# A change to a kernel

A Trainium2 kernel in Tile. Each change is traced through the code before it is run; then its result is given, and at the end why.

## The inputs

From the reference program:

~~~python
kernel_name = 'mk_conv_preact_d1_conv_nchw128_9bf02f'
def setup_inputs(seed: int = 0):
    np.random.seed(seed)
    _w = jnp.asarray
    def _rec_inputs():
        import jax
        import jax.numpy as jnp
        _gk = jax.random.key(seed)
        x = -0.000296 + 1 * jax.random.normal(jax.random.fold_in(_gk, 1), (160, 128, 32, 32), jnp.float32)
        return x
    x = _rec_inputs()
    def _L0_conv_setup():
        import jax, jax.numpy as jnp
        import numpy as np
        N = 5
        IN_CH = 128
        OUT_CH = 128
        K = 3
        STRIDE = 1
        PAD = 1
        RES_DENOS = (3.0, 5.0)
        def _ste_floor(v):
            return v + jax.lax.stop_gradient(jnp.floor(v) - v)
        key = jax.random.key(seed)
        kx, ku = jax.random.split(key)
        D = IN_CH * OUT_CH * K * K
        x = jax.random.normal(kx, (160, IN_CH, 32, 32), dtype=jnp.float32)
        U = jax.random.normal(ku, (N, D), dtype=jnp.float32) * jnp.sqrt(2.0 / D).astype(jnp.float32)
        return {'x': x, 'U': U}
    _L0_conv_all = _L0_conv_setup()
    _L0_conv_in = {k: v for k, v in _L0_conv_all.items() if k in ('U', )}
    del _L0_conv_all
    return {
        "x": x,
        "L0_conv_U": _L0_conv_in["U"],
    }
~~~

## The kernel

This version passes the check below.

~~~python
from contextlib import ExitStack
import concourse.bass as bass
import concourse.tile as tile
from concourse import mybir
from concourse._compat import with_exitstack
from concourse.masks import make_identity
F32 = mybir.dt.float32
I32 = mybir.dt.int32
MM = mybir.dt.float16
ALU = mybir.AluOpType
ACTF = mybir.ActivationFunctionType
AX = mybir.AxisListType
PSUM = bass.MemoryType.PSUM
N_SETS = 5
GROUP = 4
TAPS = 9
ROW = 3
EPS = 1e-5
NB = 4
SCALE = 512.0
WIDEST = 128.0
ROUND = 12582912.0
class Steps:
    def __init__(self, nc, pool):
        self.nc = nc
        self.pool = pool
        self.s2z = self.col("s2z")
        self.far = self.col("fari", I32)
    def col(self, tag, dt=F32):
        return self.pool.tile([self.nc.NUM_PARTITIONS, 1], dt, tag=tag, name=tag)
    def from_range(self, extg):
        nc, col = self.nc, self.col
        def divide_exact(tag, a, m):
            q0, rem, q1 = col(tag + "q0"), col(tag + "rem"), col(tag)
            nc.vector.tensor_scalar_mul(q0, a, 1.0 / m)
            nc.vector.scalar_tensor_tensor(rem, q0, -(m - 1.0), a, ALU.mult, ALU.add)
            nc.vector.tensor_sub(rem, rem, q0)
            nc.vector.scalar_tensor_tensor(q1, rem, 1.0 / m, q0, ALU.mult, ALU.add)
            return q1
        def parts(tag, s):
            r, nr, hi, lo = col(tag + "r"), col(tag + "nr"), col(tag + "hi"), col(tag + "lo")
            nc.vector.reciprocal(r, s)
            nc.vector.tensor_scalar_mul(nr, r, -1.0)
            nc.vector.tensor_single_scalar(
                hi.bitcast(I32), s.bitcast(I32), -4096, op=ALU.bitwise_and
            )
            nc.vector.tensor_sub(lo, s, hi)
            return r, nr, hi, lo
        span = col("span")
        nc.vector.tensor_add(span, extg[:, 0:1], extg[:, 1:2])
        self.s1 = divide_exact("s1", span, 3.0)
        self.parts1 = parts("s1", self.s1)
        self.s2 = divide_exact("s2", self.s1, 5.0)
        self.parts2 = parts("s2", self.s2)
        nc.vector.tensor_scalar_mul(self.s2z, self.s2, 1.0 / SCALE)
        big, far = col("big"), col("far")
        nc.vector.tensor_reduce(big, extg, AX.X, ALU.max)
        nc.vector.scalar_tensor_tensor(far, span, WIDEST, big, ALU.mult, ALU.is_lt)
        nc.vector.tensor_copy(self.far, far)
    def floor_div(self, k, v, n, t, parts):
        nc = self.nc
        r, nr, hi, lo = parts
        yield nc.vector.tensor_scalar(n, v, r, ROUND, ALU.mult, ALU.add)
        yield nc.vector.tensor_scalar_add(n, n, -ROUND)
        yield nc.vector.scalar_tensor_tensor(t, n, hi, v, ALU.mult, ALU.subtract)
        yield nc.vector.scalar_tensor_tensor(t, n, lo, t, ALU.mult, ALU.add)
        yield nc.vector.scalar_tensor_tensor(t, t, nr, n, ALU.mult, ALU.add)
        yield nc.vector.tensor_tensor(t, t, n, ALU.is_lt)
        yield nc.vector.tensor_sub(k, n, t)
    def quantise(self, pool, un, name, combine):
        nc = self.nc
        nn, tt, k1, k2, v1, rest = (
            pool.tile(list(un.shape), F32, tag=tag, name=f"{tag}_{name}")
            for tag in ("nn", "tt", "k1", "k2", "v1", "rest")
        )
        yield from self.floor_div(k1, un, nn, tt, self.parts1)
        yield nc.vector.tensor_scalar_mul(v1, k1, self.s1)
        yield nc.vector.tensor_sub(rest, un, v1)
        yield from self.floor_div(k2, rest, nn, tt, self.parts2)
        yield combine(k1, k2, v1)
def run(steps):
    for _ in steps:
        pass
def group_mean_matrix(nc, pool):
    P = nc.NUM_PARTITIONS
    gavg = pool.tile([P, P // GROUP, GROUP], F32, tag="gavg", name="gavg")
    nc.gpsimd.memset(gavg, 1.0 / GROUP)
    nc.gpsimd.affine_select(
        out=gavg, in_=gavg, compare_op=ALU.is_ge, fill=0.0, base=0,
        pattern=[[-GROUP, P // GROUP], [0, GROUP]], channel_multiplier=1,
    )
    nc.gpsimd.affine_select(
        out=gavg, in_=gavg, compare_op=ALU.is_ge, fill=0.0, base=GROUP - 1,
        pattern=[[GROUP, P // GROUP], [0, GROUP]], channel_multiplier=-1,
    )
    return gavg.rearrange("p g k -> p (g k)")
class Statistics:
    def __init__(self, nc, small, psum, gavg, mhalf, nb, scale, name):
        self.nc, self.small, self.psum, self.gavg, self.mhalf = nc, small, psum, gavg, mhalf
        self.nb, self.scale, self.name = nb, scale, name
        self.mv = self.tile("mv", [nb, 2])
    def tile(self, tag, shape):
        return self.small.tile(
            [self.nc.NUM_PARTITIONS, *shape], F32, tag=tag, name=f"{tag}{self.name}"
        )
    def image(self, j, image):
        half = image.shape[1] // 2
        st = self.small.tile(
            [self.nc.NUM_PARTITIONS, 2, 6], F32, tag="st", name=f"st{self.name}_{j}"
        )
        for h in range(2):
            self.nc.vector.bn_stats(st[:, h, :], image[:, h * half : (h + 1) * half])
        self.nc.vector.bn_aggr(self.mv[:, j, :], st)
    def means(self):
        self.pg = self.psum.tile(
            [self.nc.NUM_PARTITIONS, 2, self.nb], F32, tag="pg", name=f"pg{self.name}"
        )
        self.nc.tensor.matmul(
            self.pg[:, 0, :], self.gavg, self.mv[:, :, 0], start=True, stop=True
        )
    def deviations(self):
        nc, mv = self.nc, self.mv
        self.gm = self.tile("gm", [self.nb])
        nc.vector.tensor_copy(self.gm, self.pg[:, 0, :])
        self.dv = self.tile("dv", [self.nb])
        nc.vector.tensor_sub(self.dv, mv[:, :, 0], self.gm)
        nc.vector.tensor_mul(self.dv, self.dv, self.dv)
        nc.vector.tensor_add(self.dv, self.dv, mv[:, :, 1])
    def variances(self):
        self.nc.tensor.matmul(self.pg[:, 1, :], self.gavg, self.dv, start=True, stop=True)
    def scales(self):
        nc = self.nc
        ve = self.tile("ve", [self.nb])
        nc.vector.tensor_scalar_add(ve, self.pg[:, 1, :], EPS)
        self.rstd = self.tile("rstd", [self.nb])
        nc.gpsimd.tensor_tensor(self.rstd, ve, self.mhalf[:, : self.nb], ALU.pow)
        if self.scale != 1.0:
            nc.gpsimd.tensor_scalar_mul(self.rstd, self.rstd, self.scale)
def general_path(tc, keep, steps, x, u, out):
    nc = tc.nc
    IMGS, C, H, W = x.shape
    P = nc.NUM_PARTITIONS
    xv = x.rearrange("(b n) c h w -> n c b (h w)", n=N_SETS)
    ov = out.rearrange("(b n) c h w -> n c b (h w)", n=N_SETS)
    uv = u.rearrange("n (o i k) -> n o i k", o=C, k=TAPS)
    far = nc.values_load(steps.far[0:1, 0:1], min_val=0, max_val=1)
    with tc.If(far > 0), ExitStack() as ctx:
        one = ctx.enter_context(tc.tile_pool(name="g_one", bufs=1))
        psum = ctx.enter_context(tc.tile_pool(name="g_psum", bufs=1, space=PSUM))
        ident = one.tile([P, P], F32, tag="ident", name="g_ident")
        make_identity(nc, ident)
        gavg = group_mean_matrix(nc, one)
        mhalf = one.tile([P, 1], F32, tag="mhalf", name="g_mhalf")
        nc.gpsimd.memset(mhalf, -0.5)
        pad = one.tile([P, H + 2, W + 2], F32, tag="pad", name="g_pad")
        nc.gpsimd.memset(pad, 0.0)
        for n in range(N_SETS):
            un = one.tile([P, C, TAPS], F32, tag="u", name=f"g_u{n}")
            nc.sync.dma_start(un, uv[n])
            wn = one.tile([P, C, TAPS], F32, tag="w", name=f"g_w{n}")
            def combine(k1, k2, v1, wn=wn):
                return nc.vector.scalar_tensor_tensor(
                    wn, k2, steps.s2, v1, ALU.mult, ALU.add
                )
            run(steps.quantise(one, un, f"g{n}", combine))
            wt = one.tile([P, TAPS, C], F32, tag="wt", name=f"g_wt{n}")
            for k in range(TAPS):
                pt = psum.tile([P, C], F32, tag="pt", name=f"g_pt{n}_{k}")
                nc.tensor.transpose(pt, wn[:, :, k], ident)
                nc.scalar.copy(wt[:, k, :], pt)
            with tc.For_i(0, IMGS // N_SETS, 1) as b:
                xt = one.tile([P, H * W], F32, tag="xt", name=f"g_xt{n}")
                nc.sync.dma_start(xt, xv[n, :, bass.ds(b, 1), :])
                stats = Statistics(nc, one, psum, gavg, mhalf, 1, 1.0, f"g{n}")
                stats.image(0, xt)
                stats.means()
                stats.deviations()
                stats.variances()
                stats.scales()
                nc.vector.tensor_scalar(
                    pad[:, 1 : H + 1, 1 : W + 1],
                    xt.rearrange("p (h w) -> p h w", w=W),
                    stats.gm, stats.rstd, ALU.subtract, ALU.mult,
                )
                pc = psum.tile([P, 2, H * W // 2], F32, tag="pc", name=f"g_pc{n}")
                for tap in range(TAPS):
                    kh, kw = divmod(tap, 3)
                    for h in range(2):
                        r0 = h * (H // 2) + kh
                        nc.tensor.matmul(
                            pc[:, h, :].rearrange("p (h w) -> p h w", w=W),
                            wt[:, tap, :],
                            pad[:, r0 : r0 + H // 2, kw : kw + W],
                            start=(tap == 0),
                            stop=(tap == TAPS - 1),
                        )
                xh = xt.rearrange("p (h f) -> p h f", h=2)
                nc.vector.tensor_add(xh, xh, pc)
                nc.sync.dma_start(ov[n, :, bass.ds(b, 1), :], xt)
class Main:
    LEAD = 2
    STAT_LEAD = 12
    LOAD_LEAD = 16
    FIRST = 3
    ROWS = ((4, 3, 5), (1, 0, 2), (7, 6, 8))
    def __init__(self, tc, ctx, keep, x, u, out):
        nc = self.nc = tc.nc
        self.imgs, C, self.H, self.W = x.shape
        P = self.P = nc.NUM_PARTITIONS
        assert C == P and self.H * self.W == 1024
        self.per_set = self.imgs // N_SETS
        self.xv = x.rearrange("(b n) c h w -> n c b (h w)", n=N_SETS)
        self.ov = out.rearrange("(b n) c h w -> n c b (h w)", n=N_SETS)
        self.uv = u.rearrange("n (o i k) -> n o i k", o=C, k=TAPS)
        def pool(name, bufs, **kw):
            return ctx.enter_context(tc.tile_pool(name=name, bufs=bufs, **kw))
        self.const = pool("const", 1)
        self.qpool = pool("quant", 2)
        self.xpool = pool("x", 7)
        self.zpool = pool("z", 3)
        self.parts = pool("parts", 6)
        self.small = pool("small", 3)
        self.st_small = pool("st_small", 4)
        self.ps_conv = pool("ps_conv", 3, space=PSUM)
        self.ps_stat = pool("ps_stat", 1, space=PSUM)
        self.ps_tr = pool("ps_tr", 1, space=PSUM)
        self.steps = Steps(nc, keep)
        self.chunks, self.pairs, self.pcs, self.wts = {}, {}, {}, {}
        cuts = [0, 2, 4, 8, 12, *range(16, self.imgs + 1, 8)]
        self.groups = [range(a, b) for a, b in zip(cuts, cuts[1:])]
        self.group_of = {i: k for k, g in enumerate(self.groups) for i in g}
        self.stats = {}
    def place(self, i):
        return divmod(i, self.per_set)
    def load(self, c, single=False):
        xt = self.xpool.tile([self.P, NB, 1024], F32, tag="xt", name=f"xt{c}")
        self.chunks[c] = xt
        n, b = self.place(c * NB)
        if not single:
            self.nc.sync.dma_start(xt, self.xv[n, :, b : b + NB, :])
            return
        for j in range(NB):
            self.nc.sync.dma_start(xt[:, j, :], self.xv[n, :, b + j, :])
    def image(self, i):
        return self.chunks[i // NB][:, i % NB, :]
    def weight_range(self, us):
        nc, P = self.nc, self.P
        ext = self.const.tile([P, 2, N_SETS], F32, tag="ext", name="ext")
        for n in range(N_SETS):
            nc.vector.tensor_reduce(ext[:, 0, n : n + 1], us[n], AX.XY, ALU.max)
            nc.vector.tensor_reduce(
                ext[:, 1, n : n + 1], us[n], AX.XY, ALU.min, negate=True
            )
        ext1 = self.const.tile([P, 2], F32, tag="ext1", name="ext1")
        nc.vector.tensor_reduce(ext1, ext, AX.X, ALU.max)
        return ext1
    def over_partitions(self, ext1, ident):
        nc, P = self.nc, self.P
        rows = self.ps_tr.tile([1, 2, P], F32, tag="pt", name="rows")
        for k in range(2):
            nc.tensor.transpose(rows[:, k, :], ext1[:, k : k + 1], ident)
        yield
        top = self.const.tile([1, 2], F32, tag="top", name="top")
        nc.vector.tensor_reduce(top, rows, AX.X, ALU.max)
        ones = self.const.tile([1, P], F32, tag="ones", name="ones")
        nc.vector.memset(ones, 1.0)
        spread = self.ps_tr.tile([P, 2], F32, tag="pt", name="spread")
        nc.tensor.matmul(spread, ones, top, start=True, stop=True)
        yield
        extg = self.const.tile([P, 2], F32, tag="extg", name="extg")
        nc.vector.tensor_copy(extg, spread)
        self.steps.from_range(extg)
    def make_row(self, n, row):
        nc, P = self.nc, self.P
        m = self.qpool.tile([P, P, ROW], MM, tag="m", name=f"m{n}_{row}")
        def combine(k1, k2, v1):
            return nc.vector.scalar_tensor_tensor(m, k1, 5.0, k2, ALU.mult, ALU.add)
        un = self.us[n][:, :, ROW * row : ROW * row + ROW]
        yield from self.steps.quantise(self.qpool, un, f"{n}_{row}", combine)
        pt = self.ps_tr.tile([P, ROW, P], MM, tag="pt", name=f"pt{n}_{row}")
        for k in range(ROW):
            nc.tensor.transpose(pt[:, k, :], m[:, :, k], self.ident)
        wt = self.const.tile([P, ROW, P], MM, tag=f"wt{n}_{row}", name=f"wt{n}_{row}")
        nc.scalar.copy(wt, pt)
        self.wts[n, row] = wt
    def measure(self, i):
        k = self.group_of[i]
        g = self.groups[k]
        if i == g.start:
            self.stats[k] = Statistics(
                self.nc, self.small, self.ps_stat, self.gavg, self.mhalf, len(g), SCALE, k
            )
        self.stats[k].image(i - g.start, self.image(i))
    def normalise(self, i):
        nc = self.nc
        st = self.stats[self.group_of[i]]
        j = i - self.groups[self.group_of[i]].start
        z = self.zpool.tile([self.P, 1024], F32, tag="z", name=f"z{i}")
        nc.vector.tensor_scalar(
            z, self.image(i), st.gm[:, j : j + 1], st.rstd[:, j : j + 1],
            ALU.subtract, ALU.mult,
        )
        hi, lo = (
            self.parts.tile([self.P, self.H, self.W], MM, tag=t, name=f"{t}{i}")
            for t in ("hi", "lo")
        )
        nc.scalar.copy(hi.rearrange("p h w -> p (h w)"), z)
        self.pairs[i] = (hi, lo, z)
    def remainder(self, i):
        hi, lo, z = self.pairs[i]
        hi_flat, lo_flat = (t.rearrange("p h w -> p (h w)") for t in (hi, lo))
        self.nc.vector.tensor_sub(lo_flat, z, hi_flat)
    def conv(self, i, row, halves=(0, 1)):
        nc, H, W = self.nc, self.H, self.W
        n, _ = self.place(i)
        if i not in self.pcs:
            self.pcs[i] = self.ps_conv.tile([self.P, 2, 512], F32, tag="pc", name=f"pc{i}")
        pc = self.pcs[i].rearrange("p a (h w) -> p a h w", w=W)
        first, final = self.ROWS[0][0], self.ROWS[-1][-1]
        for tap in self.ROWS[row]:
            dh, dw = tap // 3 - 1, tap % 3 - 1
            c0, c1 = max(0, -dw), W - max(0, dw)
            for part in range(2):
                for h in halves:
                    top = h * (H // 2)
                    r0, r1 = max(top, -dh), min(top + H // 2, H - dh)
                    nc.tensor.matmul(
                        pc[:, h, r0 - top : r1 - top, c0:c1],
                        self.wts[n, tap // ROW][:, tap % ROW, :],
                        self.pairs[i][part][:, r0 + dh : r1 + dh, c0 + dw : c1 + dw],
                        start=(tap == first and part == 0),
                        stop=(tap == final and part == 1),
                    )
    def residual(self, i):
        pc = self.pcs.pop(i)
        del self.pairs[i]
        n, b = self.place(i)
        xj = self.image(i).rearrange("p (h f) -> p h f", h=2)
        halves = [slice(0, 1), slice(1, 2)] if i == self.imgs - 1 else [slice(0, 2)]
        for h in halves:
            self.nc.vector.scalar_tensor_tensor(
                xj[:, h], pc[:, h], self.steps.s2z, xj[:, h], ALU.mult, ALU.add
            )
            if i >= self.imgs - NB:
                to = self.ov[n, :, b, :].rearrange("p (h f) -> p h f", h=2)
                self.nc.scalar.dma_start(to[:, h], xj[:, h])
        if i < self.imgs - NB and i % NB == NB - 1:
            self.nc.scalar.dma_start(
                self.ov[n, :, b - NB + 1 : b + 1, :], self.chunks[i // NB]
            )
    def run(self):
        nc, P = self.nc, self.P
        self.us = []
        for n in range(N_SETS):
            un = self.const.tile([P, P, TAPS], F32, tag=f"u{n}", name=f"u{n}")
            (nc.sync, nc.scalar)[n % 2].dma_start(un, self.uv[n])
            self.us.append(un)
        self.load(0, single=True)
        self.load(1)
        self.load(2)
        warm = self.const.tile([P, 1], F32, tag="warm", name="warm")
        nc.vector.memset(warm, 0.0)
        nc.scalar.copy(warm, warm)
        ident = self.const.tile([P, P], F32, tag="ident", name="ident")
        make_identity(nc, ident)
        self.ident = self.const.tile([P, P], MM, tag="ident16", name="ident16")
        nc.gpsimd.tensor_copy(self.ident, ident)
        self.gavg = group_mean_matrix(nc, self.const)
        self.mhalf = self.const.tile([P, 8], F32, tag="mhalf", name="mhalf")
        nc.gpsimd.memset(self.mhalf, -0.5)
        ext1 = self.weight_range(self.us)
        over = self.over_partitions(ext1, ident)
        next(over)
        self.measure(0)
        next(over)
        self.measure(1)
        self.stats[0].means()
        run(over)
        row = self.make_row(0, 1)
        def take(steps, count):
            for _ in range(count):
                next(steps, None)
        take(row, 2)
        self.stats[0].deviations()
        self.stats[0].variances()
        take(row, 2)
        self.stats[0].scales()
        take(row, 6)
        self.normalise(0)
        take(row, 2)
        self.normalise(1)
        run(row)
        self.remainder(0)
        self.remainder(1)
        self.conv(0, 0)
        self.conv(1, 0)
        row = self.make_row(0, 0)
        self.measure(2)
        self.measure(3)
        self.stats[1].means()
        take(row, 2)
        self.stats[1].deviations()
        self.stats[1].variances()
        take(row, 4)
        self.stats[1].scales()
        take(row, 4)
        self.normalise(2)
        take(row, 3)
        self.remainder(2)
        run(row)
        self.conv(2, 0)
        for i in range(self.FIRST):
            self.conv(i, 1)
        row = self.make_row(0, 2)
        take(row, 8)
        self.normalise(3)
        take(row, 3)
        self.remainder(3)
        run(row)
        for i in range(4, 8):
            self.measure(i)
        ready, measured, loaded, later = [self.stats[2]], 8, 3, None
        middle = []
        for i in range(self.imgs):
            n, b = self.place(i)
            final = i == self.imgs - 1
            for st in ready:
                st.means()
            for st in middle:
                st.variances()
            if self.FIRST + 1 <= i + self.LEAD < self.imgs:
                self.normalise(i + self.LEAD)
            if i < self.FIRST:
                self.conv(i, 2)
            elif not final:
                for r in range(len(self.ROWS)):
                    self.conv(i, r)
            else:
                for h in range(2):
                    for r in range(len(self.ROWS)):
                        self.conv(i, r, (h,))
            if i > 0:
                self.residual(i - 1)
            if self.FIRST + 1 <= i + self.LEAD < self.imgs:
                self.remainder(i + self.LEAD)
            for st in middle:
                st.scales()
            for st in ready:
                st.deviations()
            middle, ready = ready, []
            ahead = i + 9 if i < 8 else min(2 * i + 2, i + self.STAT_LEAD + 1)
            while measured < min(self.imgs, ahead):
                self.measure(measured)
                k = self.group_of[measured]
                measured += 1
                if measured == self.groups[k].stop:
                    ready.append(self.stats[k])
            if b == self.per_set * 3 // 8 and n + 1 < N_SETS:
                later = (s for row in (1, 0, 2) for s in self.make_row(n + 1, row))
            if later is not None:
                take(later, 4)
                if b == self.per_set - 1:
                    run(later)
            while loaded * NB < min(self.imgs, i + self.LOAD_LEAD):
                self.load(loaded)
                loaded += 1
        self.residual(self.imgs - 1)
@with_exitstack
def preact_conv_kernel(
    ctx: ExitStack,
    tc: tile.TileContext,
    x: bass.AP,
    u: bass.AP,
    out: bass.AP,
):
    keep = ctx.enter_context(tc.tile_pool(name="keep", bufs=1))
    with ExitStack() as main_ctx, tc.manual_schedule():
        main = Main(tc, main_ctx, keep, x, u, out)
        main.run()
    general_path(tc, keep, main.steps, x, u, out)
_INS = ["x", "L0_conv_U"]
_OUTS = [((160, 128, 32, 32), "float32")]
def kernel(**inputs):
    import numpy as _np
    import concourse.bacc as _bacc
    import concourse.tile as _tile
    from concourse import mybir as _mybir
    from concourse.bass_utils import run_bass_kernel_spmd as _run
    nc = _bacc.Bacc("TRN2", target_bir_lowering=False, num_devices=1)
    arrays, args = {}, []
    for name in _INS:
        a = _np.ascontiguousarray(inputs[name])
        arrays[f"in_{name}_dram"] = a
        args.append(nc.dram_tensor(f"in_{name}_dram", a.shape, _mybir.dt.from_np(a.dtype), kind="ExternalInput").ap())
    for i, (shape, dtype) in enumerate(_OUTS):
        dt = _mybir.dt.from_np(_np.dtype(dtype))
        args.append(nc.dram_tensor(f"out_{i}_dram", shape, dt, kind="ExternalOutput").ap())
    with _tile.TileContext(nc) as tc:
        preact_conv_kernel(tc, *args)
    r = _run(nc, [arrays], core_ids=[0])
    got = tuple(r.results[0][f"out_{i}_dram"] for i in range(len(_OUTS)))
    return got[0]
~~~

## The check

Each version is built for the chip and then run in the instruction-level simulator with its race detector on. The run must end, and the outputs must be finite and agree with the reference within bounds. A version can fail by a data race, a semaphore race, a deadlock, NaN or inf, wrong values, a read of memory that it has not written, or a refusal by the build. The simulator fills memory that was never written with NaN and refuses most reads of bytes that still belong to an earlier tile. Tile gives a tile its slot at its first write; tiles of one tag take their slots in the order in which the code first writes them, while other ready work may be reordered; a deadlock over slots is found when the kernel is built. The race detector takes semaphore waits and drains, with what follows from them, as order. Queue order serves between TensorE's matmuls and transposes, except in the row-tile case below; on another engine it does not order a compute instruction's write after an earlier compute instruction's read, whatever the distance. It also counts as data races, when nothing orders them, two engines on one PSUM bank and 32-partition quadrant, reads included; two matmuls from different row tiles of one tiling mode into one bank and quadrant; and two Pool instructions in which different Q7 cores both read or both write the same 16 partitions, the cores being counted from each operand's start partition. A wait on an engine's compute instruction covers its earlier compute instructions. Most reads of SBUF or PSUM bytes last written under another tensor's name are refused, padding included.

## Change 1, to the kernel above

~~~diff
--- before.py
+++ after.py
@@ -18,13 +18,15 @@
 EPS = 1e-5
 NB = 4
 SCALE = 512.0
-WIDEST = 128.0
+DOWN = 2.0**-10
+WIDEST = 40.0
 ROUND = 12582912.0
 class Steps:
     def __init__(self, nc, pool):
         self.nc = nc
         self.pool = pool
         self.s2z = self.col("s2z")
+        self.s2d = self.col("s2d")
         self.far = self.col("fari", I32)
     def col(self, tag, dt=F32):
         return self.pool.tile([self.nc.NUM_PARTITIONS, 1], dt, tag=tag, name=tag)
@@ -53,6 +55,7 @@
         self.s2 = divide_exact("s2", self.s1, 5.0)
         self.parts2 = parts("s2", self.s2)
         nc.vector.tensor_scalar_mul(self.s2z, self.s2, 1.0 / SCALE)
+        nc.vector.tensor_scalar_mul(self.s2d, self.s2, 0.5 / SCALE / DOWN)
         big, far = col("big"), col("far")
         nc.vector.tensor_reduce(big, extg, AX.X, ALU.max)
         nc.vector.scalar_tensor_tensor(far, span, WIDEST, big, ALU.mult, ALU.is_lt)
@@ -111,6 +114,20 @@
         for h in range(2):
             self.nc.vector.bn_stats(st[:, h, :], image[:, h * half : (h + 1) * half])
         self.nc.vector.bn_aggr(self.mv[:, j, :], st)
+    def image_sum(self, j, image, junk):
+        nc = self.nc
+        total = self.tile("total", [1])
+        nc.scalar.activation(junk, image, ACTF.Copy, accum_out=total)
+        self.minus = self.tile("minus", [1])
+        nc.vector.tensor_scalar_mul(self.minus, total, -1.0 / image.shape[1])
+        nc.vector.tensor_scalar_mul(self.mv[:, j, 0:1], total, 1.0 / image.shape[1])
+    def image_square(self, j, image, junk):
+        nc = self.nc
+        squares = self.tile("squares", [1])
+        nc.scalar.activation(
+            junk, image, ACTF.Square, bias=self.minus, accum_out=squares
+        )
+        nc.vector.tensor_scalar_mul(self.mv[:, j, 1:2], squares, 1.0 / image.shape[1])
     def means(self):
         self.pg = self.psum.tile(
             [self.nc.NUM_PARTITIONS, 2, self.nb], F32, tag="pg", name=f"pg{self.name}"
@@ -136,6 +153,9 @@
         nc.gpsimd.tensor_tensor(self.rstd, ve, self.mhalf[:, : self.nb], ALU.pow)
         if self.scale != 1.0:
             nc.gpsimd.tensor_scalar_mul(self.rstd, self.rstd, self.scale)
+        self.shift = self.tile("shift", [self.nb])
+        nc.gpsimd.tensor_tensor(self.shift, self.gm, self.rstd, ALU.mult)
+        nc.gpsimd.tensor_scalar_mul(self.shift, self.shift, -1.0)
 def general_path(tc, keep, steps, x, u, out):
     nc = tc.nc
     IMGS, C, H, W = x.shape
@@ -198,11 +218,11 @@
                 nc.vector.tensor_add(xh, xh, pc)
                 nc.sync.dma_start(ov[n, :, bass.ds(b, 1), :], xt)
 class Main:
-    LEAD = 2
-    STAT_LEAD = 12
-    LOAD_LEAD = 16
+    STAT_LEAD = 13
+    LOAD_LEAD = 17
     FIRST = 3
-    ROWS = ((4, 3, 5), (1, 0, 2), (7, 6, 8))
+    COLS = (1, 0, 2)
+    G, SUM, DIFF, MINUS_G2 = slice(0, 3), 3, 4, 5
     def __init__(self, tc, ctx, keep, x, u, out):
         nc = self.nc = tc.nc
         self.imgs, C, self.H, self.W = x.shape
@@ -215,17 +235,21 @@
         def pool(name, bufs, **kw):
             return ctx.enter_context(tc.tile_pool(name=name, bufs=bufs, **kw))
         self.const = pool("const", 1)
-        self.qpool = pool("quant", 2)
-        self.xpool = pool("x", 7)
+        self.qpool = pool("quant", 1)
+        self.wpool = pool("weights", 2)
+        self.xpool = pool("x", 6)
         self.zpool = pool("z", 3)
-        self.parts = pool("parts", 6)
+        self.parts = pool("parts", 5)
+        self.rows = pool("rows", 3)
+        self.evac = pool("evac", 2)
         self.small = pool("small", 3)
-        self.st_small = pool("st_small", 4)
-        self.ps_conv = pool("ps_conv", 3, space=PSUM)
+        self.ps_eo = pool("ps_eo", 2, space=PSUM)
+        self.ps_m = pool("ps_m", 1, space=PSUM)
         self.ps_stat = pool("ps_stat", 1, space=PSUM)
         self.ps_tr = pool("ps_tr", 1, space=PSUM)
         self.steps = Steps(nc, keep)
-        self.chunks, self.pairs, self.pcs, self.wts = {}, {}, {}, {}
+        self.chunks, self.z, self.hi, self.v, self.eo, self.m = {}, {}, {}, {}, {}, {}
+        self.wts = {}
         cuts = [0, 2, 4, 8, 12, *range(16, self.imgs + 1, 8)]
         self.groups = [range(a, b) for a, b in zip(cuts, cuts[1:])]
         self.group_of = {i: k for k, g in enumerate(self.groups) for i in g}
@@ -270,82 +294,153 @@
         extg = self.const.tile([P, 2], F32, tag="extg", name="extg")
         nc.vector.tensor_copy(extg, spread)
         self.steps.from_range(extg)
-    def make_row(self, n, row):
+    def make_column(self, n, col):
         nc, P = self.nc, self.P
-        m = self.qpool.tile([P, P, ROW], MM, tag="m", name=f"m{n}_{row}")
+        m = self.qpool.tile([P, P, ROW], MM, tag="m", name=f"m{n}_{col}")
         def combine(k1, k2, v1):
             return nc.vector.scalar_tensor_tensor(m, k1, 5.0, k2, ALU.mult, ALU.add)
-        un = self.us[n][:, :, ROW * row : ROW * row + ROW]
-        yield from self.steps.quantise(self.qpool, un, f"{n}_{row}", combine)
-        pt = self.ps_tr.tile([P, ROW, P], MM, tag="pt", name=f"pt{n}_{row}")
+        un = self.us[n].rearrange("o i (r c) -> o i r c", c=ROW)[:, :, :, col]
+        yield from self.steps.quantise(self.qpool, un, f"{n}_{col}", combine)
+        pt = self.ps_tr.tile([P, ROW, P], MM, tag="pt", name=f"pt{n}_{col}")
         for k in range(ROW):
             nc.tensor.transpose(pt[:, k, :], m[:, :, k], self.ident)
-        wt = self.const.tile([P, ROW, P], MM, tag=f"wt{n}_{row}", name=f"wt{n}_{row}")
-        nc.scalar.copy(wt, pt)
-        self.wts[n, row] = wt
-    def measure(self, i):
+        wt = self.wpool.tile([P, 6, P], MM, tag=f"wt{col}", name=f"wt{n}_{col}")
+        nc.scalar.copy(wt[:, self.G, :], pt)
+        nc.scalar.mul(wt[:, self.MINUS_G2, :], pt[:, 2, :], -1.0)
+        outer = self.qpool.tile([P, P], MM, tag="outer", name=f"outer{n}_{col}")
+        nc.gpsimd.tensor_tensor(outer, wt[:, 0, :], wt[:, 2, :], ALU.add)
+        nc.gpsimd.tensor_tensor(wt[:, self.SUM, :], outer, wt[:, 1, :], ALU.add)
+        nc.gpsimd.tensor_tensor(wt[:, self.DIFF, :], outer, wt[:, 1, :], ALU.subtract)
+        self.wts[n, col] = wt
+    def measure(self, i, stage=None):
         k = self.group_of[i]
         g = self.groups[k]
-        if i == g.start:
+        if k not in self.stats:
             self.stats[k] = Statistics(
                 self.nc, self.small, self.ps_stat, self.gavg, self.mhalf, len(g), SCALE, k
             )
-        self.stats[k].image(i - g.start, self.image(i))
+        st, j, image = self.stats[k], i - g.start, self.image(i)
+        if i % 2 == 0:
+            st.image(j, image)
+            return
+        for s in (0, 1) if stage is None else (stage,):
+            junk = self.evac.tile([self.P, 1024], MM, tag="junk", name=f"junk{i}_{s}")
+            (st.image_sum, st.image_square)[s](j, image, junk)
     def normalise(self, i):
         nc = self.nc
         st = self.stats[self.group_of[i]]
         j = i - self.groups[self.group_of[i]].start
         z = self.zpool.tile([self.P, 1024], F32, tag="z", name=f"z{i}")
-        nc.vector.tensor_scalar(
-            z, self.image(i), st.gm[:, j : j + 1], st.rstd[:, j : j + 1],
-            ALU.subtract, ALU.mult,
-        )
-        hi, lo = (
-            self.parts.tile([self.P, self.H, self.W], MM, tag=t, name=f"{t}{i}")
-            for t in ("hi", "lo")
-        )
-        nc.scalar.copy(hi.rearrange("p h w -> p (h w)"), z)
-        self.pairs[i] = (hi, lo, z)
-    def remainder(self, i):
-        hi, lo, z = self.pairs[i]
-        hi_flat, lo_flat = (t.rearrange("p h w -> p (h w)") for t in (hi, lo))
-        self.nc.vector.tensor_sub(lo_flat, z, hi_flat)
-    def conv(self, i, row, halves=(0, 1)):
+        nc.scalar.activation(
+            z, self.image(i), ACTF.Identity,
+            bias=st.shift[:, j : j + 1], scale=st.rstd[:, j : j + 1],
+        )
+        self.z[i] = z
+    def high_part(self, i):
+        hi = self.parts.tile([self.P, self.H, self.W], MM, tag="hi", name=f"hi{i}")
+        self.nc.scalar.copy(hi.rearrange("p h w -> p (h w)"), self.z[i])
+        self.hi[i] = hi
+    def low_part(self, i):
+        lo = self.los[i % len(self.los)]
+        self.nc.vector.tensor_sub(
+            lo[:, 1 : self.H + 1, :].rearrange("p h w -> p (h w)"),
+            self.z.pop(i),
+            self.hi[i].rearrange("p h w -> p (h w)"),
+        )
+        return lo
+    def combinations(self, i):
+        nc, P, H, W = self.nc, self.P, self.H, self.W
+        lo = self.los[i % len(self.los)]
+        d = self.rows.tile([P, H, W], MM, tag="d", name=f"d{i}")
+        st = self.rows.tile([P, 2, H // 2, W], MM, tag="st", name=f"st_{i}")
+        nc.vector.tensor_sub(d, lo[:, 0:H, :], lo[:, 2 : H + 2, :])
+        pairs = lo[:, 1 : H + 1, :].rearrange("p (i a) w -> p a i w", a=2)
+        nc.vector.tensor_add(st[:, 0], pairs[:, 0], pairs[:, 1])
+        nc.vector.tensor_sub(st[:, 1], pairs[:, 1], pairs[:, 0])
+        self.v[i] = (d, st)
+    def taps(self, i, part, col, target, last):
         nc, H, W = self.nc, self.H, self.W
+        tile, top = part
         n, _ = self.place(i)
-        if i not in self.pcs:
-            self.pcs[i] = self.ps_conv.tile([self.P, 2, 512], F32, tag="pc", name=f"pc{i}")
-        pc = self.pcs[i].rearrange("p a (h w) -> p a h w", w=W)
-        first, final = self.ROWS[0][0], self.ROWS[-1][-1]
-        for tap in self.ROWS[row]:
-            dh, dw = tap // 3 - 1, tap % 3 - 1
+        dw = col - 1
+        c0, c1 = max(0, -dw), W - max(0, dw)
+        for k in (1, 0, 2):
+            for h in range(2):
+                h0 = h * (H // 2)
+                r0, r1 = max(h0, 1 - k), min(h0 + H // 2, H + 1 - k)
+                s0 = r0 + k - 1 + top
+                nc.tensor.matmul(
+                    target[:, h, r0 - h0 : r1 - h0, c0:c1],
+                    self.wts[n, col][:, k, :],
+                    tile[:, s0 : s0 + r1 - r0, c0 + dw : c1 + dw],
+                    start=(col == self.COLS[0] and k == 1 and top == 0),
+                    stop=(last and k == 2),
+                )
+    def banks(self, pool, tag, i):
+        return pool.tile([self.P, 2, self.H // 2, self.W], F32, tag=tag, name=f"{tag}{i}")
+    def conv_direct(self, i, col):
+        if i not in self.eo:
+            self.eo[i] = self.banks(*((self.ps_eo, "eo") if i < 2 else (self.ps_m, "m")), i)
+        self.taps(i, (self.hi[i], 0), col, self.eo[i], False)
+        lo = self.los[i % len(self.los)]
+        self.taps(i, (lo, 1), col, self.eo[i], col == self.COLS[-1])
+    def conv(self, i):
+        nc, W = self.nc, self.W
+        n, _ = self.place(i)
+        d, st = self.v.pop(i)
+        def product(target, kind, source, col, start, stop):
+            dw = col - 1
             c0, c1 = max(0, -dw), W - max(0, dw)
-            for part in range(2):
-                for h in halves:
-                    top = h * (H // 2)
-                    r0, r1 = max(top, -dh), min(top + H // 2, H - dh)
-                    nc.tensor.matmul(
-                        pc[:, h, r0 - top : r1 - top, c0:c1],
-                        self.wts[n, tap // ROW][:, tap % ROW, :],
-                        self.pairs[i][part][:, r0 + dh : r1 + dh, c0 + dw : c1 + dw],
-                        start=(tap == first and part == 0),
-                        stop=(tap == final and part == 1),
-                    )
+            nc.tensor.matmul(
+                target[:, :, c0:c1],
+                self.wts[n, col][:, kind, :],
+                source[:, :, c0 + dw : c1 + dw],
+                start=start,
+                stop=stop,
+            )
+        m = self.m[i] = self.banks(self.ps_m, "m", i)
+        for a, kind in enumerate((self.SUM, self.DIFF)):
+            for col in self.COLS:
+                product(
+                    m[:, a], kind, st[:, a], col, col == self.COLS[0], col == self.COLS[-1]
+                )
+        eo = self.eo[i] = self.banks(self.ps_eo, "eo", i)
+        for col in self.COLS:
+            self.taps(i, (self.hi[i], 0), col, eo, False)
+            for a, kind in enumerate((0, self.MINUS_G2)):
+                for h in range(2):
+                    rows = slice(h * 16 + a, h * 16 + 16, 2)
+                    to = eo[:, h].rearrange("p (i a) w -> p i a w", a=2)[:, :, a, :]
+                    product(to, kind, d[:, rows, :], col, False, col == self.COLS[-1])
+    def leave(self, i):
+        m = self.evac.tile([self.P, 2, 512], MM, tag="mm", name=f"mm{i}")
+        self.nc.scalar.mul(m, self.m.pop(i).rearrange("p a i w -> p a (i w)"), DOWN)
+        self.m[i] = m
+    def add_pairs(self, i):
+        nc = self.nc
+        m = self.m.pop(i)
+        pq = self.evac.tile([self.P, 1024], MM, tag="pq", name=f"pq{i}")
+        rows = pq.rearrange("p (i a w) -> p i a w", a=2, w=self.W)
+        m = m.rearrange("p a (i w) -> p a i w", w=self.W)
+        nc.vector.tensor_add(rows[:, :, 0], m[:, 0], m[:, 1])
+        nc.vector.tensor_sub(rows[:, :, 1], m[:, 0], m[:, 1])
+        xj = self.image(i)
+        nc.gpsimd.scalar_tensor_tensor(
+            xj, pq, self.steps.s2d, xj, ALU.mult, ALU.add
+        )
     def residual(self, i):
-        pc = self.pcs.pop(i)
-        del self.pairs[i]
+        eo = self.eo.pop(i)
+        del self.hi[i]
         n, b = self.place(i)
-        xj = self.image(i).rearrange("p (h f) -> p h f", h=2)
-        halves = [slice(0, 1), slice(1, 2)] if i == self.imgs - 1 else [slice(0, 2)]
-        for h in halves:
-            self.nc.vector.scalar_tensor_tensor(
-                xj[:, h], pc[:, h], self.steps.s2z, xj[:, h], ALU.mult, ALU.add
-            )
-            if i >= self.imgs - NB:
-                to = self.ov[n, :, b, :].rearrange("p (h f) -> p h f", h=2)
-                self.nc.scalar.dma_start(to[:, h], xj[:, h])
-        if i < self.imgs - NB and i % NB == NB - 1:
-            self.nc.scalar.dma_start(
+        xj = self.image(i)
+        self.nc.vector.scalar_tensor_tensor(
+            xj, eo.rearrange("p h r w -> p (h r w)"), self.steps.s2z, xj,
+            ALU.mult, ALU.add,
+        )
+        if i >= self.imgs - NB:
+            self.nc.sync.dma_start(self.ov[n, :, b, :], self.image(i))
+        elif i % NB == NB - 1:
+            self.nc.sync.dma_start(
                 self.ov[n, :, b - NB + 1 : b + 1, :], self.chunks[i // NB]
             )
     def run(self):
@@ -368,87 +463,97 @@
         self.gavg = group_mean_matrix(nc, self.const)
         self.mhalf = self.const.tile([P, 8], F32, tag="mhalf", name="mhalf")
         nc.gpsimd.memset(self.mhalf, -0.5)
+        self.los = []
+        for k in range(3):
+            lo = self.const.tile([P, self.H + 2, self.W], MM, tag=f"lo{k}", name=f"lo{k}")
+            nc.gpsimd.memset(lo, 0.0)
+            self.los.append(lo)
         ext1 = self.weight_range(self.us)
         over = self.over_partitions(ext1, ident)
         next(over)
+        self.measure(1)
         self.measure(0)
         next(over)
-        self.measure(1)
         self.stats[0].means()
         run(over)
-        row = self.make_row(0, 1)
+        column = self.make_column(0, 1)
         def take(steps, count):
             for _ in range(count):
                 next(steps, None)
-        take(row, 2)
+        take(column, 2)
         self.stats[0].deviations()
         self.stats[0].variances()
-        take(row, 2)
+        take(column, 2)
         self.stats[0].scales()
-        take(row, 6)
         self.normalise(0)
-        take(row, 2)
+        self.high_part(0)
         self.normalise(1)
-        run(row)
-        self.remainder(0)
-        self.remainder(1)
-        self.conv(0, 0)
-        self.conv(1, 0)
-        row = self.make_row(0, 0)
+        self.high_part(1)
+        self.measure(3)
+        take(column, 6)
+        self.low_part(0)
+        run(column)
+        self.low_part(1)
         self.measure(2)
-        self.measure(3)
+        self.conv_direct(0, 1)
+        self.conv_direct(1, 1)
         self.stats[1].means()
-        take(row, 2)
+        column = self.make_column(0, 0)
+        take(column, 2)
         self.stats[1].deviations()
         self.stats[1].variances()
-        take(row, 4)
+        take(column, 4)
         self.stats[1].scales()
-        take(row, 4)
         self.normalise(2)
-        take(row, 3)
-        self.remainder(2)
-        run(row)
-        self.conv(2, 0)
+        self.high_part(2)
+        self.normalise(3)
+        self.high_part(3)
+        take(column, 6)
+        self.low_part(2)
+        run(column)
+        self.conv_direct(2, 1)
         for i in range(self.FIRST):
-            self.conv(i, 1)
-        row = self.make_row(0, 2)
-        take(row, 8)
-        self.normalise(3)
-        take(row, 3)
-        self.remainder(3)
-        run(row)
+            self.conv_direct(i, 0)
+        column = self.make_column(0, 2)
         for i in range(4, 8):
             self.measure(i)
-        ready, measured, loaded, later = [self.stats[2]], 8, 3, None
-        middle = []
+        self.stats[2].means()
+        take(column, 6)
+        self.stats[2].deviations()
+        self.stats[2].variances()
+        take(column, 6)
+        self.stats[2].scales()
+        run(column)
+        ready, middle, measured, loaded, later = [], [], 8, 3, None
         for i in range(self.imgs):
             n, b = self.place(i)
-            final = i == self.imgs - 1
             for st in ready:
                 st.means()
             for st in middle:
                 st.variances()
-            if self.FIRST + 1 <= i + self.LEAD < self.imgs:
-                self.normalise(i + self.LEAD)
             if i < self.FIRST:
-                self.conv(i, 2)
-            elif not final:
-                for r in range(len(self.ROWS)):
-                    self.conv(i, r)
+                self.conv_direct(i, 2)
             else:
-                for h in range(2):
-                    for r in range(len(self.ROWS)):
-                        self.conv(i, r, (h,))
+                self.conv(i)
+            if self.FIRST < i + 3 < self.imgs:
+                self.normalise(i + 3)
+            if i >= self.FIRST:
+                self.leave(i)
+            if self.FIRST < i + 3 < self.imgs:
+                self.high_part(i + 3)
+            if self.FIRST <= i + 2 < self.imgs:
+                self.low_part(i + 2)
+                self.combinations(i + 2)
+            if i >= self.FIRST:
+                self.add_pairs(i)
             if i > 0:
                 self.residual(i - 1)
-            if self.FIRST + 1 <= i + self.LEAD < self.imgs:
-                self.remainder(i + self.LEAD)
             for st in middle:
                 st.scales()
             for st in ready:
                 st.deviations()
             middle, ready = ready, []
-            ahead = i + 9 if i < 8 else min(2 * i + 2, i + self.STAT_LEAD + 1)
+            ahead = i + 10 if i < 8 else min(2 * i + 4, i + self.STAT_LEAD + 1)
             while measured < min(self.imgs, ahead):
                 self.measure(measured)
                 k = self.group_of[measured]
@@ -456,7 +561,7 @@
                 if measured == self.groups[k].stop:
                     ready.append(self.stats[k])
             if b == self.per_set * 3 // 8 and n + 1 < N_SETS:
-                later = (s for row in (1, 0, 2) for s in self.make_row(n + 1, row))
+                later = (s for col in self.COLS for s in self.make_column(n + 1, col))
             if later is not None:
                 take(later, 4)
                 if b == self.per_set - 1:
~~~

### Trace

1. The diff in order.
- Constants: `WIDEST` 40, new `DOWN`; `s2d` column in `keep`.
- `Statistics`: ScalarE `image_sum`/`image_square` (tags `total`, `minus`, `squares`), and `shift` on GpSimd.
- `Main` constants: leads 13 and 17, `COLS`, six weight kinds.
- Pools: `quant` 1, `weights` 2, `x` 6, `parts` 5, `rows` 3, `evac` 2, `ps_eo` 2, `ps_m` 1.
- `make_column` replaces `make_row`; `measure` splits by parity; `normalise` moves to ScalarE.
- `high_part`, `low_part` (three fixed `lo` tiles), `combinations`, `taps`, `conv_direct`, `conv`, `leave`, `add_pairs`, and `residual` storing on sync.
- `run`: new prologue and new order inside the loop.

2. Space. PSUM: `eo` is [P,2,16,32] F32 = 4 KiB = 2 banks, times 2 = 4; `m` is 2 banks; `pg` 1; `pt` 1. That is 8 of 8. SBUF: x 98304, u 23040, lo 6528, quant 10240, weights 9216, z 12288, parts 10240, rows 12288, evac 12288, which totals 194432 plus a few KiB of small tiles. The usable amount is about 208 KiB = 212992, so it fits.

3. Is the low-part algebra right? With padded rows d0..d3 = lo[2i..2i+3]: `d` gives d0-d2 at row 2i and d1-d3 at row 2i+1; `st[:, 0]` is d1+d2, `st[:, 1]` is d2-d1. Even rows need g0(d0-d2) + (S+D)/2, odd rows need (S-D)/2 - g2(d1-d3). The code multiplies row 2i by kind 0 and row 2i+1 by `MINUS_G2`, and `add_pairs` forms m0+m1 and m0-m1. The half sits in `0.5 / SCALE / DOWN`, and `DOWN` was applied in `leave`. The values match. The sums g0±g1+g2 stay below 3·15·40 = 1800, under 2048, so they are exact in fp16.

4. Are the accumulation flags right? For `eo`, the first matmul per bank is col 1, k 1, `top == 0`: rows 0..15 and all 32 columns, start true. Everything else into that bank has start false. For `m`, col 1 with start covers the full bank `a`. The Trainium skill's PSUM page says a start clears the whole bank's bits; here only one group uses each bank, so nothing is lost.

5. Chunk slots. Chunk c loads at i = 4c-16 and needs chunk c-6, whose last image 4c-21 has its residual at i = 4c-20. For c = 6 that is i = 8 against residual(3) at i = 4. Measuring: i = 7 measures image 16 (chunk 4, loaded at i = 0); i = 10 reaches 23 (chunk 5, loaded at i = 4); i = 11 measures 24 (chunk 6, i = 8). Every measured image has its load first.

6. Statistics timing. Group 3 (8..11) completes at i = 2, has means at 3 and scales at 4; normalise(8) runs at i = 5. Group 4 completes at 6, scales at 8, used at 9. Group 5: 10, 12, 13. Group 6: 18, 20, 21. `pg` with one slot never has two groups open at once. `rstd`/`shift` with three slots: group 5's write at i = 12 needs group 2, last read by normalise(7) at i = 4. `mv` is filled for all j, by `bn_aggr` on even images and by the scalar sums on odd ones.

7. SBUF rotation. z(i+3) at trip i needs z(i), last read by low_part(i) at trip i-2. hi(i+3) needs hi(i-2), last read by conv(i-2). d(i+2) needs d(i-1), read at trip i-1. low_part(3) at i = 1 reuses `los[0]` after conv_direct(0,2) at i = 0; low_part(5) at i = 3 follows conv_direct(2,2) at i = 2. The pad rows of `lo` come from `memset(lo, 0.0)` and are never overwritten. Weights with two slots: set 2 starts writing at set 1, b = 12, after set 0's last conv.

8. PSUM rotation of `eo`. Prologue tiles are eo0 and eo1. eo3 is first written in conv(3) and needs eo0, released by residual(0) at i = 1. eo4 needs eo1, released by residual(1) at i = 2. eo5 needs eo3, released by residual(3) at i = 4. These advance.

9. PSUM rotation of `m`. Who holds the single slot when conv(3) starts? `(self.ps_eo, "eo") if i < 2 else (self.ps_m, "m")` puts image 2's accumulator, "m2", in the one slot of `ps_m`. It is written by conv_direct(2, ·), finishing at i = 2. Its only reader is `residual(2)`, through `eo = self.eo.pop(i)`, called by `if i > 0: self.residual(i - 1)` at i = 3.
Trip 3 in code order: conv(3), normalise(6), leave(3), high_part(6), low_part(5), combinations(5), add_pairs(3), residual(2). conv(3) opens with `m = self.m[i] = self.banks(self.ps_m, "m", i)` and matmuls into it, so its first matmul waits for m2's release.

10. Could VectorE reach residual(2) anyway? Its queue in trip 3 holds low_part(5), combinations(5), then add_pairs(3)'s `tensor_add(rows[:, :, 0], m[:, 0], m[:, 1])`, then residual(2). That add reads `mm3`, written by leave(3) on ScalarE, which reads m3, which needs conv(3)'s matmuls. The ring is: conv(3) waits for residual(2); residual(2) stands behind add_pairs(3) in VectorE's in-order queue; add_pairs(3) waits for leave(3); leave(3) waits for conv(3). `tc.manual_schedule()` wraps `main.run()`, so the printed order is taken as the engine order. No earlier line releases m2: trips 0 to 2 call only residual(0) and residual(1). The ring is closed.

11. Later trips would be free of this: m4 needs m3, read only by leave(3) at trip 3. The fault is confined to the hand-over from image 2 to image 3.

12. New operands. GpSimd operands in `shift`, `outer`, `add_pairs` are all SBUF, none in PSUM. ScalarE and VectorE do the PSUM reads. `accum_out` tiles are F32. Whether the builder accepts `scalar_tensor_tensor` on GpSimd is something the Trainium skill does not say; no printed line shows a refusal.

13. Weighing: algebra, space, flags and the other rotations hold. The single `m` slot held by image 2 across conv(3) is certain under the written order and would be met while slots are assigned at build. The forecast is a deadlock; the remaining doubt is whether the scheduler may lift residual(2) above add_pairs(3), or refuses some operand first.

Verdict before the run: it deadlocks (chance of passing: 8 in 100).

### Result

The version was refused by the build.

~~~text
ValueError: I-661: Engine Pool is invalid for TensorScalarPtr instruction. Must be DVE. A scalar_tensor_tensor runs only on the Vector engine (DVE), and the compiler refuses the program. Use nc.vector.scalar_tensor_tensor
  line 604, in kernel: preact_conv_kernel(tc, *args)
  line 584, in preact_conv_kernel: main.run()
  line 548, in run: self.add_pairs(i)
  line 428, in add_pairs: nc.gpsimd.scalar_tensor_tensor(
~~~

## Trying a fix

I-661 refuses a TensorScalarPtr instruction on Pool. The change's `add_pairs` issues `nc.gpsimd.scalar_tensor_tensor(` at line 428, reached from `self.add_pairs(i)` at line 548, first at `i = 3`. The message allows this form only on the Vector engine. No other printed call uses it on Pool, so moving it to `nc.vector` keeps one fused pass and the same arithmetic. Tracing stopped there, before the slot ring of steps 9 and 10 could be judged: "m2" holds the only `ps_m` slot until `residual(2)`, while conv(3) fills the next `m` ahead of it. A repair must therefore also put `residual(2)` before conv(3). Doing that at `i == self.FIRST` alone adds no bank and keeps the order of every other trip.

~~~diff
--- before.py
+++ after.py
@@ -426,5 +426,5 @@
         nc.vector.tensor_sub(rows[:, :, 1], m[:, 0], m[:, 1])
         xj = self.image(i)
-        nc.gpsimd.scalar_tensor_tensor(
+        nc.vector.scalar_tensor_tensor(
             xj, pq, self.steps.s2d, xj, ALU.mult, ALU.add
         )
@@ -535,4 +535,6 @@
                 self.conv_direct(i, 2)
             else:
+                if i == self.FIRST:
+                    self.residual(i - 1)
                 self.conv(i)
             if self.FIRST < i + 3 < self.imgs:
@@ -547,5 +549,5 @@
             if i >= self.FIRST:
                 self.add_pairs(i)
-            if i > 0:
+            if i > 0 and i != self.FIRST:
                 self.residual(i - 1)
             for st in middle:
~~~

The fused operation now runs on the engine that the message names, with the same SBUF operands. `residual(2)` needs only conv_direct(2, 2) from trip 2, so it can release the `m` slot before conv(3) asks for it, and each residual is still emitted once. PSUM stays at 8 banks and no tile is added. What remains is a refusal or a race in code past line 548 that the first build never reached. Chance of passing: 77 in 100.

The patched version stopped with an error in the simulator.

~~~text
RuntimeError: I-645: start=False matmul into eo3_616 outside an open accumulation group in that PSUM bank (none started, already stopped, or the data belongs to another group): missing start=True?
~~~

### A second try, on top of the first

The first try's fault is gone: the version built, ran in the simulator and reached eo3, so neither I-661 nor a slot deadlock remains. I-645 is another fault that they hid. In `conv(3)` each bank `eo[:, h]` opens with the hi tap at col 1, `k == 1`. The loops then run col, `a`, `h`, and `product` gets `stop` as `col == self.COLS[-1]`. At col 2 that is true for `a == 0`, so both banks close; the following `a == 1` matmuls with `MINUS_G2` arrive with `start` False, in a stopped group. Only the last matmul of each bank may stop, which is col 2 with `a == 1`. The `m` banks and `conv_direct` already stop once per bank, so this line alone needs mending.

~~~diff
--- before.py
+++ after.py
@@ -412,5 +412,8 @@
                     rows = slice(h * 16 + a, h * 16 + 16, 2)
                     to = eo[:, h].rearrange("p (i a) w -> p i a w", a=2)[:, :, a, :]
-                    product(to, kind, d[:, rows, :], col, False, col == self.COLS[-1])
+                    product(
+                        to, kind, d[:, rows, :], col, False,
+                        col == self.COLS[-1] and a == 1,
+                    )
     def leave(self, i):
         m = self.evac.tile([self.P, 2, 512], MM, tag="mm", name=f"mm{i}")
~~~

Each `eo` bank now has one start, at its full-bank centre tap, and one stop, at the final `MINUS_G2` matmul. The final matmul covers only odd rows and 31 columns, but the passing kernel's closing tap also left part of its bank uncovered. Values, tiles and order stay as they were. The remaining risk lies in the race check or the numbers of trips from 3 on, which the run had not finished. Chance of passing: 82 in 100.

The patched version passed the check.

The run confirms that with all hunks applied the version builds and passes; it was not run on a chip. The move to `nc.vector` cures the refusal, and gives up Pool's share of the residual sum, which Vector now forms. The second try's hunk only quiets the simulator's check. The hoist of `residual(2)` was never tested alone, so no run shows that a slot deadlock stood behind the refusal. The first try says "must therefore also put `residual(2)` before conv(3)"; this is too strong, since in the ring as traced it would be enough to put it before `add_pairs(3)` in Vector's queue.

## Why change 1 failed

Two rules decide the case. The first comes from the first message: a `scalar_tensor_tensor` may be issued on the Vector engine only. Before the change every such call was on `nc.vector`.

The second comes from the simulator's message in the first try: where the simulator checks the accumulation group, as it does for these matmuls, a matmul with `start` False must fall in an open accumulation group of its bank, so only a group's last matmul in that bank may carry `stop`. Before the change one condition, `stop=(tap == final and part == 1)`, was met by a single matmul per bank. The change's `product` gave `stop` to both kinds of the last column.

The Trainium skill's PSUM page says that the stop flag has no observable effect in hardware. The last hunk therefore changes only what the simulator checks, while the move to `nc.vector` cures the refusal.

On a chip. The build refuses this version, so no program exists and nothing reaches a chip.

The trace in hindsight. Step 12 went wrong. It checked that Pool's operands lie in SBUF, but left open whether the builder accepts the operation on GpSimd. Every `scalar_tensor_tensor` in the kernel before the change is on `nc.vector`, so the one in `add_pairs` was new to Pool and had to be settled there.

Step 4 is incomplete: it followed `start` through the banks but not `stop`, and so missed the second fault.

Step 13 ranked the slot deadlock first, yet a refusal of an instruction arises while `main.run()` is still issuing calls.

The ring of steps 9 and 10 follows from the printed order, but no run showed it. The patched version does not have it, since `residual(2)` is called before conv(3). The byte total of step 2 and the trips of steps 5 to 8 recount correctly.

To carry over. When a change puts an operation on an engine that has not run it in the kernel so far, check that this engine may execute that operation, as well as where its operands lie. When it splits an accumulation into new loops, follow both `start` and `stop` through each bank: one matmul opens the group, and only the last one closes it.
